# Folding the router and label-adapter weights: router product built directly in row layout, label sum moved from PE and ScalarE to VectorE

A Trainium2 kernel in raw Bass, reviewed for correctness before it was run.

## The reference

~~~python
import numpy as np
import jax
import jax.numpy as jnp
def _softmax(x, axis=-1):
    return jax.nn.softmax(x, axis=axis)
def _gelu(x):
    return jax.nn.gelu(x, approximate=True)
def _silu(x):
    return jax.nn.silu(x)
def _sigmoid(x):
    return jax.nn.sigmoid(x)
def _layernorm(x, axis=-1, eps=1e-05):
    m = jnp.mean(x, axis=axis, keepdims=True)
    v = jnp.var(x, axis=axis, keepdims=True)
    return (x - m) / jnp.sqrt(v + eps)
def _scatter_add(tgt, idx, src, axis=0):
    return tgt.at[idx].add(src)
def _segment_sum(src, seg, n):
    return jax.ops.segment_sum(src, seg, n)
kernel_name = 'mk_adaln_attn_ffn_d1_seqx_r8_f1234f'
def setup_inputs(seed: int=0):
    np.random.seed(seed)
    _w = jnp.asarray
    def _rec_inputs():
        import jax
        import jax.numpy as jnp
        _rk = jax.random.key(seed)
        x = -0.000125 + 0.9999 * jax.random.normal(jax.random.fold_in(_rk, 1), (32, 32, 512), jnp.float32)
        _lenS = 32 - jax.random.randint(jax.random.fold_in(_rk, 7), (32,), 0, max(1, 32 // 4) + 1, jnp.int32)
        _lenS2 = 32 - jax.random.randint(jax.random.fold_in(_rk, 8), (32,), 0, max(1, 32 // 4) + 1, jnp.int32)
        itok_B_0_23 = jax.random.randint(jax.random.fold_in(_rk, 11), (32,), 0, 24, jnp.int32)
        itok_B_0_2 = jax.random.randint(jax.random.fold_in(_rk, 12), (32,), 0, 3, jnp.int32)
        return (x, itok_B_0_23, itok_B_0_2)
    x, itok_B_0_23, itok_B_0_2 = _rec_inputs()
    def _L0_cond_setup():
        import jax, jax.numpy as jnp
        import numpy as np
        R = 16
        ALPHA = 32
        SCALING = ALPHA / R
        SLOTS = 32
        IN_F = 512
        OUT_F = 512
        B, T = (8, 128)
        key = jax.random.key(seed)
        k1, k2, k3, k4, k5, k6 = jax.random.split(key, 6)
        x = jax.random.normal(k1, (B, T, IN_F), dtype=jnp.float32)
        adapter_mapping = jax.random.randint(k2, (B,), 0, SLOTS, dtype=jnp.int32)
        W = jax.random.normal(k3, (OUT_F, IN_F), dtype=jnp.float32) * 0.02
        b = jax.random.normal(k4, (OUT_F,), dtype=jnp.float32) * 0.02
        lora_As = jax.random.normal(k5, (SLOTS, IN_F, R), dtype=jnp.float32) * 0.02
        lora_Bs = jax.random.normal(k6, (SLOTS, R, OUT_F), dtype=jnp.float32) * 0.02
        return {'x': x, 'adapter_mapping': adapter_mapping, 'W': W, 'b': b, 'lora_As': lora_As, 'lora_Bs': lora_Bs}
    _L0_cond_all = _L0_cond_setup()
    _L0_cond_in = {k: v for k, v in _L0_cond_all.items() if k in ('W', 'b', 'lora_As', 'lora_Bs')}
    del _L0_cond_all
    def _L0_attn_setup():
        import jax, jax.numpy as jnp
        import numpy as np
        D_IN = 512
        D_OUT = 512
        HEADS = 32
        KV_GROUPS = 8
        HEAD_DIM = D_OUT // HEADS
        GROUP_SIZE = HEADS // KV_GROUPS
        CONTEXT_LEN = 512
        ROPE_BASE = 10000.0
        BATCH, TOKENS = (1, 256)
        def _rope_tables(context_length, head_dim, theta_base):
            inv_freq = 1.0 / theta_base ** (np.arange(0, head_dim, 2)[:head_dim // 2].astype(np.float32) / head_dim)
            pos = np.arange(context_length, dtype=np.float32)
            angles = pos[:, None] * inv_freq[None, :]
            angles = np.concatenate([angles, angles], axis=1)
            return (jnp.asarray(np.cos(angles), jnp.float32), jnp.asarray(np.sin(angles), jnp.float32))
        def _apply_rope(x, cos, sin):
            hd = x.shape[-1]
            x1, x2 = (x[..., :hd // 2], x[..., hd // 2:])
            rotated = jnp.concatenate([-x2, x1], axis=-1)
            return x * cos + rotated * sin
        key = jax.random.key(seed)
        kx, kq, kk, kv, ko = jax.random.split(key, 5)
        s = 0.02
        x = jax.random.normal(kx, (BATCH, TOKENS, D_IN), jnp.float32)
        Wq = jax.random.normal(kq, (D_IN, D_OUT), jnp.float32) * s
        Wk = jax.random.normal(kk, (D_IN, KV_GROUPS * HEAD_DIM), jnp.float32) * s
        Wv = jax.random.normal(kv, (D_IN, KV_GROUPS * HEAD_DIM), jnp.float32) * s
        Wo = jax.random.normal(ko, (D_OUT, D_OUT), jnp.float32) * s
        cos, sin = _rope_tables(CONTEXT_LEN, HEAD_DIM, ROPE_BASE)
        return {'x': x, 'Wq': Wq, 'Wk': Wk, 'Wv': Wv, 'Wo': Wo, 'cos': cos, 'sin': sin}
    _L0_attn_all = _L0_attn_setup()
    _L0_attn_in = {k: v for k, v in _L0_attn_all.items() if k in ('Wq', 'Wk', 'Wv', 'Wo', 'cos', 'sin')}
    del _L0_attn_all
    def _L0_cond2_setup():
        import jax, jax.numpy as jnp
        import numpy as np
        B, S, D_IN, D_OUT = (4, 256, 512, 512)
        R, NUM_LABELERS = (32, 5)
        LORA_SCALING = 16 / 32
        key = jax.random.key(seed)
        k1, k2, k3, k4, k5 = jax.random.split(key, 5)
        x = jax.random.normal(k1, (B, S, D_IN), dtype=jnp.float32)
        labeler_index = jax.random.randint(k2, (B,), 0, NUM_LABELERS, dtype=jnp.int64)
        W = jax.random.normal(k3, (D_OUT, D_IN), dtype=jnp.float32) * 0.02
        lora_A = jax.random.normal(k4, (NUM_LABELERS, D_IN, R), dtype=jnp.float32) * 0.02
        lora_B_w = jax.random.normal(k5, (D_OUT, R), dtype=jnp.float32) * 0.02
        return {'x': x, 'labeler_index': labeler_index, 'W': W, 'lora_A': lora_A, 'lora_B_w': lora_B_w}
    _L0_cond2_all = _L0_cond2_setup()
    _L0_cond2_in = {k: v for k, v in _L0_cond2_all.items() if k in ('W', 'lora_A', 'lora_B_w')}
    del _L0_cond2_all
    def _L0_ffn_setup():
        import jax, jax.numpy as jnp
        import numpy as np
        LORA_SCALE = 16.0 / jnp.sqrt(16.0)
        TOP_K = 2
        key = jax.random.key(seed)
        k1, k2, k3, k4 = jax.random.split(key, 4)
        B_, S, D, O, E, R = (4, 256, 512, 512, 4, 16)
        x = jax.random.normal(k1, (B_, S, D), dtype=jnp.float32)
        router_w = jax.random.normal(k2, (E, D), dtype=jnp.float32) * 0.02
        A = jax.random.normal(k3, (E, R, D), dtype=jnp.float32) * 0.02
        B = jax.random.normal(k4, (O,), dtype=jnp.float32)
        B = jax.random.normal(k4, (E, O, R), dtype=jnp.float32) * 0.02
        return {'x': x, 'router_w': router_w, 'A': A, 'B': B}
    _L0_ffn_all = _L0_ffn_setup()
    _L0_ffn_in = {k: v for k, v in _L0_ffn_all.items() if k in ('router_w', 'A', 'B')}
    del _L0_ffn_all
    return {'x': x, 'itok_B_0_23': itok_B_0_23, 'itok_B_0_2': itok_B_0_2, 'L0_cond_W': _L0_cond_in['W'], 'L0_cond_b': _L0_cond_in['b'], 'L0_cond_lora_As': _L0_cond_in['lora_As'], 'L0_cond_lora_Bs': _L0_cond_in['lora_Bs'], 'L0_attn_Wq': _L0_attn_in['Wq'], 'L0_attn_Wk': _L0_attn_in['Wk'], 'L0_attn_Wv': _L0_attn_in['Wv'], 'L0_attn_Wo': _L0_attn_in['Wo'], 'L0_attn_cos': _L0_attn_in['cos'], 'L0_attn_sin': _L0_attn_in['sin'], 'L0_cond2_W': _L0_cond2_in['W'], 'L0_cond2_lora_A': _L0_cond2_in['lora_A'], 'L0_cond2_lora_B_w': _L0_cond2_in['lora_B_w'], 'L0_ffn_router_w': _L0_ffn_in['router_w'], 'L0_ffn_A': _L0_ffn_in['A'], 'L0_ffn_B': _L0_ffn_in['B']}
def reference(x, itok_B_0_23, itok_B_0_2, L0_cond_W, L0_cond_b, L0_cond_lora_As, L0_cond_lora_Bs, L0_attn_Wq, L0_attn_Wk, L0_attn_Wv, L0_attn_Wo, L0_attn_cos, L0_attn_sin, L0_cond2_W, L0_cond2_lora_A, L0_cond2_lora_B_w, L0_ffn_router_w, L0_ffn_A, L0_ffn_B):
    import jax
    import jax.numpy as jnp
    def _L0_cond_ref(x, adapter_mapping, W, b, lora_As, lora_Bs):
        import jax, jax.numpy as jnp
        import numpy as np
        R = 16
        ALPHA = 32
        SCALING = ALPHA / R
        SLOTS = 32
        IN_F = 512
        OUT_F = 512
        B, T = (8, 128)
        base_out = jnp.einsum('bti,oi->bto', x, W) + b
        A = lora_As[adapter_mapping]
        Bm = lora_Bs[adapter_mapping]
        lora_h = jnp.einsum('bti,bir->btr', x, A)
        lora_out = jnp.einsum('btr,bro->bto', lora_h, Bm)
        return base_out + lora_out * SCALING
    def _L0_attn_ref(x, Wq, Wk, Wv, Wo, cos, sin):
        import jax, jax.numpy as jnp
        import numpy as np
        D_IN = 512
        D_OUT = 512
        HEADS = 32
        KV_GROUPS = 8
        HEAD_DIM = D_OUT // HEADS
        GROUP_SIZE = HEADS // KV_GROUPS
        CONTEXT_LEN = 512
        ROPE_BASE = 10000.0
        BATCH, TOKENS = (1, 256)
        def _rope_tables(context_length, head_dim, theta_base):
            inv_freq = 1.0 / theta_base ** (np.arange(0, head_dim, 2)[:head_dim // 2].astype(np.float32) / head_dim)
            pos = np.arange(context_length, dtype=np.float32)
            angles = pos[:, None] * inv_freq[None, :]
            angles = np.concatenate([angles, angles], axis=1)
            return (jnp.asarray(np.cos(angles), jnp.float32), jnp.asarray(np.sin(angles), jnp.float32))
        def _apply_rope(x, cos, sin):
            hd = x.shape[-1]
            x1, x2 = (x[..., :hd // 2], x[..., hd // 2:])
            rotated = jnp.concatenate([-x2, x1], axis=-1)
            return x * cos + rotated * sin
        B, T, _ = x.shape
        q = (x @ Wq).reshape(B, T, HEADS, HEAD_DIM).transpose(0, 2, 1, 3)
        k = (x @ Wk).reshape(B, T, KV_GROUPS, HEAD_DIM).transpose(0, 2, 1, 3)
        v = (x @ Wv).reshape(B, T, KV_GROUPS, HEAD_DIM).transpose(0, 2, 1, 3)
        cos_t, sin_t = (cos[:T], sin[:T])
        q = _apply_rope(q, cos_t, sin_t)
        k = _apply_rope(k, cos_t, sin_t)
        qg = q.reshape(B, KV_GROUPS, GROUP_SIZE, T, HEAD_DIM)
        scores = jnp.einsum('bgptd,bgsd->bgpts', qg, k)
        causal = jnp.triu(jnp.ones((T, T), bool), k=1)
        scores = jnp.where(causal, -jnp.inf, scores)
        weights = jax.nn.softmax(scores / jnp.sqrt(jnp.float32(HEAD_DIM)), axis=-1)
        ctx = jnp.einsum('bgpts,bgsd->bgptd', weights, v)
        ctx = ctx.reshape(B, HEADS, T, HEAD_DIM).transpose(0, 2, 1, 3).reshape(B, T, D_OUT)
        return ctx @ Wo
    def _L0_cond2_ref(x, labeler_index, W, lora_A, lora_B_w):
        import jax, jax.numpy as jnp
        import numpy as np
        B, S, D_IN, D_OUT = (4, 256, 512, 512)
        R, NUM_LABELERS = (32, 5)
        LORA_SCALING = 16 / 32
        base = jnp.einsum('bsi,oi->bso', x, W)
        labelers_A = lora_A[labeler_index]
        low = jnp.einsum('bsi,bir->bsr', x, labelers_A)
        delta = jnp.einsum('bsr,or->bso', low, lora_B_w) * LORA_SCALING
        return base + delta
    def _L0_ffn_ref(x, router_w, A, B):
        import jax, jax.numpy as jnp
        import numpy as np
        LORA_SCALE = 16.0 / jnp.sqrt(16.0)
        TOP_K = 2
        D = x.shape[-1]
        flat = x.reshape(-1, D)
        logits = flat @ router_w.T
        topk_vals, topk_idx = jax.lax.top_k(logits, TOP_K)
        sparse = jnp.full_like(logits, -jnp.inf)
        rows = jnp.arange(logits.shape[0])[:, None]
        sparse = sparse.at[rows, topk_idx].set(topk_vals)
        gates = jax.nn.softmax(sparse, axis=-1)
        mid = jnp.einsum('tf,erf->ter', flat, A)
        all_deltas = jnp.einsum('ter,eor->teo', mid, B) * LORA_SCALE
        delta = jnp.einsum('te,teo->to', gates, all_deltas)
        return delta.reshape(*x.shape[:-1], -1)
    x = x + _L0_attn_ref(_L0_cond_ref(x, itok_B_0_23, L0_cond_W, L0_cond_b, L0_cond_lora_As, L0_cond_lora_Bs), L0_attn_Wq, L0_attn_Wk, L0_attn_Wv, L0_attn_Wo, L0_attn_cos, L0_attn_sin)
    x = x + _L0_ffn_ref(_L0_cond2_ref(x, itok_B_0_2, L0_cond2_W, L0_cond2_lora_A, L0_cond2_lora_B_w), L0_ffn_router_w, L0_ffn_A, L0_ffn_B)
    return x
_drawn_inputs = setup_inputs
def setup_inputs(seed=0):
    import zlib
    import numpy as np
    out = dict(_drawn_inputs(seed))
    spreads = {}
    factors = {'L0_cond_b': 8.0,
     'L0_cond_lora_As': 8.0,
     'L0_cond_lora_Bs': 8.0,
     'L0_attn_Wq': 8.0,
     'L0_attn_Wk': 8.0,
     'L0_attn_cos': 8.0,
     'L0_attn_sin': 8.0,
     'L0_cond2_lora_A': 7.624,
     'L0_cond2_lora_B_w': 7.707}
    for name, (base, spread) in spreads.items():
        noise = np.random.default_rng([zlib.crc32(name.encode()), seed]).standard_normal(out[name].shape)
        drawn = base * np.exp(spread * noise) if base else spread * noise
        out[name] = jnp.asarray(drawn.astype(out[name].dtype))
    for name, factor in factors.items():
        out[name] = (out[name] * factor).astype(out[name].dtype)
    return out
~~~

## The kernel before

This version passed the check below.

Parts that the change does not touch are left out, as marked.

~~~python
from contextlib import ExitStack
import numpy as np
import concourse.bass as bass
from concourse import mybir
F32 = mybir.dt.float32
F32R = mybir.dt.float32r
I32 = mybir.dt.int32
ALU = mybir.AluOpType
ACT = mybir.ActivationFunctionType
AX = mybir.AxisListType
P = 128
B, T, D = 32, 32, 512
KT = D // P
G = 4
SEQ = B // G
TOK = SEQ * T
TT = TOK // P
HD, NG, PH = 16, 8, 4
R1, R2 = 16, 32
SLOTS, LABELS = 32, 5
E, R = 4, 16
EW = E * R + E
PAIRS = SEQ // 2
NEG = -3.0e38
STEPS = 9
POOL_SLOTS, ACT_SLOTS = 3, 2
C_ID, C_SEL, C_CAUSAL, C_KG, C_SLOT, C_LABEL, C_TRI, C_SIGN, C_N = 0, 128, 384, 416, 420, 428, 432, 464, 465
M_CS, M_BIAS, M_SMALL = 0, 2 * T, 2 * T + KT
M_N = M_SMALL + C_N - C_CAUSAL
# ... lines 30 to 49 left out
def program(nc, xt, xn, idt, wt, wq, wkv, wo, w2, mix_in, small_in, lA, lB, consts, out):
    ctx = ExitStack()
    with ctx:
        def sb(name, shape, dt=F32):
            return ctx.enter_context(nc.sbuf_tensor(name, shape, dt))
        def sem(name):
            return ctx.enter_context(nc.semaphore(name))
        K = sb("K", [P, C_CAUSAL])
        mix = sb("mixed", [P, M_N])
        ids = sb("ids", [1, 2, B], I32)
        Wn = sb("Wn", [P, KT, D])
        W2 = Wn
        WT = [sb(f"WT{i}", [P, KT, D], F32R) for i in "hl"]
        Wqn = sb("Wqn", [P, KT, D])
# ... lines 64 to 67 left out
        BT = [sb("BTh", [P, D], F32R),
              sb("BTl", [P, D], F32R)]
        RL = sb("RL", [P, LABELS, KT, EW])
        RS = sb("RS", [P, SEQ, KT, EW])
# ... lines 72 to 76 left out
        yS = [sb(f"yT{i}", [P, KT, TOK], F32R) for i in "hl"]
        qx = sb("qx", [P, PH, TOK])
        kx = sb("kx", [P, TOK])
        kv = sb("kv", [P, 2, TOK])
        qkc = sb("qkc", [P, PH + 1, TOK])
        qks = sb("qks", [P, PH + 1, TOK])
        sin2 = sb("sin2", [P, T])
        qr = sb("qr", [P, SEQ, PH, T])
        kr = sb("kr", [P, TOK])
        Kbd = sb("Kbd", [P, SEQ, NG // 2, T])
        Vbd = sb("Vbd", [P, SEQ, 2, 2 * HD])
        sm = sb("sm", [P, 2, 2 * NG, T])
        C4 = sm[:].rearrange("p i a b -> p (i a b)")[:, 0:4 * EW].rearrange("p (l n) -> p l n", l=4)
        mx = sb("mx", [P, PAIRS, 2 * NG])
        ex = sb("ex", [P, PAIRS, 2 * NG, T])
        su = sb("su", [P, PAIRS, 2 * NG])
        ri = sb("ri", [P, PAIRS, 2 * NG])
        PT = sb("PT", [P, 2, 4, P])
        RTT = PT[0:EW].rearrange("p i s n -> p (i s n)")[:, 0:D]
        cT = [sb(f"cT{i}", [P, PH, SEQ, T], F32R) for i in "hl"]
        xres = sb("xres", [P, TT, D])
        x1 = sb("x1", [P, 2, TT, D])
        xG = [x1[:, i].rearrange("p t (k n) -> p (t k) n", k=2) for i in range(2)]
        early = x1[:].rearrange("p a t d -> p (a t d)")
        RAT = early[:, W_RAT:W_BW].rearrange("p (c n) -> p c n", c=KT)
        Bw4 = early[:, W_BW:W_A2T].rearrange("p (c m) -> p c m", c=KT)
        A2T = early[:, W_A2T:W_BT].rearrange("p (i k m) -> p i k m", i=2, k=KT)
        Btn = RS[:].rearrange("p s k n -> p (s k n)")[:, 0:D]
        x1T = sb("x1T", [P, TT, KT, P])
        Wkvn = x1T[:].rearrange("p t (k n) m -> p (t k) n m", n=2)
        still = sb("still", [P, P])
        mid = sb("mid", [P, TT, EW])
        m1 = sb("m1", [P, TT])
        lm = sb("lm", [P, TT, E])
        above = sb("above", [P, TT, E, 2, E])
        rk = sb("rk", [P, TT, E])
        le = sb("le", [P, TT, E])
        gw = sb("gw", [P, TT, E])
        gs = sb("gs", [P, TT])
        gr = sb("gr", [P, TT])
        mg = sb("mg", [P, TT, 2, E * R])
        mgT = sb("mgT", [P, TT, P], F32R)
        bank = [ctx.enter_context(nc.psum_tensor(f"bank{i}", [P, 512], F32)) for i in range(8)]
        FR, SMALL, SC, YB, ZB, XB = bank[0:2], bank[2], bank[3:5], bank[5], bank[6], bank[7]
        d_ids, d_K, d_mix, d_kv, d_o, d_w2, d_small, d_bt, d_xres, d_rs, d_slot_pool, d_slot_act = map(
            sem, "d_ids d_K d_mix d_kv d_o d_w2 d_small d_bt d_xres d_rs d_slot_pool d_slot_act".split())
        d_W = [sem(f"d_W{k}") for k in range(KT)]
        d_q = [sem(f"d_q{k}") for k in range(2)]
        d_x = [[sem(f"d_x{i}{h}") for h in range(2)] for i in range(3)]
        d_out = [sem(f"d_out{i}") for i in range(2)]
        d_slot = [sem(f"d_slot{i}") for i in range(2)]
        RTT_ps, RTT_sb, C4_ps, C4_sb, RL_ps, RL_sb, BT_h, zeroed, signed, blank = map(
            sem, "RTT_ps RTT_sb C4_ps C4_sb RL_ps RL_sb BT_h zeroed signed blank".split())
        WT_h, WT_l, Wq_h, Wq_l, Wkv_h, Wkv_l, Wo_h, Wo_l, BT_l, xT_h, xT_l, yT_h, yT_l, cT_l = map(
            sem, "WT_h WT_l Wq_h Wq_l Wkv_h Wkv_l Wo_h Wo_l BT_l xT_h xT_l yT_h yT_l cT_l".split())
        h_ps, h_sb, y_half, y_ps, q_ps, q_sb, kv_ps, kv_sb, kx_sb, k_sin, q_sin, k_cos, q_cos = map(
            sem, "h_ps h_sb y_half y_ps q_ps q_sb kv_ps kv_sb kx_sb k_sin q_sin k_cos q_cos".split())
        k_rope, q_rope, kbd_sb, vs_ps, vbd_sb = map(sem, "k_rope q_rope kbd_sb vs_ps vbd_sb".split())
        sc_ps, masked, maxed, shifted, exped, summed, recip, normed, pt_ps, pt_sb, ctx_ps, ctx_sb = map(
            sem, "sc_ps masked maxed shifted exped summed recip normed pt_ps pt_sb ctx_ps ctx_sb".split())
        wo_ps, x1_sb, x1T_ps, x1T_sb, mid_ps, mid_sb = map(
            sem, "wo_ps x1_sb x1T_ps x1T_sb mid_ps mid_sb".split())
        g_step, g_exp, g_mid, mgT_ps, mgT_h, mgT_l, dl_ps, fin_sb = map(
            sem, "g_step g_exp g_mid mgT_ps mgT_h mgT_l dl_ps fin_sb".split())
        ident = K[:, C_ID:C_ID + P]
        COS, SIN = mix[:, M_CS:M_CS + T], mix[:, M_CS + T:M_CS + 2 * T]
        bias = mix[:, M_BIAS:M_BIAS + KT]
        def small(col, n):
            return mix[:, M_SMALL + col - C_CAUSAL:M_SMALL + col - C_CAUSAL + n]
        def flat(ap):
            return ap.rearrange("p a b -> p (a b)")
        def load_slots(eng, g, seqs, arrived):
# ... lines 149 to 156 left out
        def _(sp):
# ... lines 158 to 165 left out
            def load_labels(g):
                if g:
                    sp.wait_ge(mid_ps, TT * g)
                else:
                    sp.wait_ge(RL_sb, KT)
                    sp.wait_ge(BT_l, 1)
                for s in range(SEQ):
                    label = sp.value_load(ids[0:1, 1, g * SEQ + s:g * SEQ + s + 1], min_val=0, max_val=LABELS - 1)
                    sp.dma_start(RS[:, s].rearrange("p k n -> p (k n)"),
                                 RL[:, bass.ds(label, 1)].rearrange("p a k n -> p (a k n)")).then_inc(d_rs, 16)
            def load_xres():
                for t in range(TT):
# ... lines 178 to 189 left out
            def load_constants():
                sp.dma_start(K[:], consts[:, 0:C_CAUSAL]).then_inc(d_K, 16)
            def load_mix():
                sp.dma_start(mix[:], mix_in).then_inc(d_mix, 16)
# ... lines 194 to 198 left out
            def load_w2():
                sp.wait_ge(WT_l, KT)
                sp.dma_start(W2[:], w2).then_inc(d_w2, 16)
            def load_small():
                sp.dma_start(early[:, 0:W_BT], small_in[:, 0:W_BT]).then_inc(d_small, 16)
# ... lines 204 to 245 left out
        def _(act):
            def load_w(k):
                act.dma_start(Wn[:, k], wt[k]).then_inc(d_W[k], 16)
            def load_wq(i):
                act.dma_start(Wqn[:, 2 * i:2 * i + 2], wq[:, 2 * i:2 * i + 2]).then_inc(d_q[i], 16)
            def first_slot(i):
                act.wait_ge(d_ids, 16)
                load_slots(act, 0, [POOL_SLOTS + i], d_slot_act)
            def copy(dst, src):
                return nc.scalar.copy(dst, src)
            def load_exp():
                act.wait_ge(zeroed, 1)
                nc.scalar.activation(gs[:], gr[:], ACT.Exp)
            def x_high(g, h):
                act.wait_ge(d_x[g % 3][h], 16 * (g // 3 + 1))
                if g:
                    act.wait_ge(y_ps, 2 * g)
                copy(flat(xT[0][:, 2 * h:2 * h + 2]), flat(xF[g % 3][:, 2 * h:2 * h + 2])).then_inc(xT_h, 1)
            def w_high(k):
                act.wait_ge(d_W[k], 16)
                copy(WT[0][:, k], Wn[:, k]).then_inc(WT_h, 1)
            def wq_high(c):
                act.wait_ge(d_q[c // 2], 16)
                copy(flat(Wq[0][:, c]), Wqn[:, c]).then_inc(Wq_h, 1)
            def wkv_high(i):
                act.wait_ge(d_kv, 16)
                copy(Wkv[0][:, 2 * i:2 * i + 2], Wkvn[:, 2 * i:2 * i + 2]).then_inc(Wkv_h, 1)
            def wo_high(h):
                act.wait_ge(d_o, 16)
                copy(Wo[0][:, h], Won[:, h]).then_inc(Wo_h, 1)
            def y_high(g, h):
                if g == 0:
                    act.wait_ge(d_mix, 16)
                act.wait_ge(y_ps, 2 * g + h + 1)
                for c in (2 * h, 2 * h + 1):
                    nc.scalar.activation(yS[0][:, c, :], FR[h][:, (c % 2) * TOK:(c % 2 + 1) * TOK], ACT.Identity,
                                         bias=bias[:, c:c + 1]).then_inc(yT_h, 1)
            def swap(dst, src):
                for r in range(0, P, 32):
                    i = copy(dst[r:r + 32], src[r ^ 32:(r ^ 32) + 32])
                return i
            def q_swap(g, h):
                act.wait_ge(q_ps, 2 * g + h + 1)
                swap(flat(qx[:, 2 * h:2 * h + 2]), FR[h][:]).then_inc(q_sb, 1)
            def kv_copy(g):
                act.wait_ge(kv_ps, g + 1)
                copy(flat(kv[:]), SMALL[:]).then_inc(kv_sb, 1)
            def k_swap(g):
                swap(kx[:], SMALL[:, 0:TOK]).then_inc(kx_sb, 1)
            def v_copy(g):
                act.wait_ge(vs_ps, g + 1)
                copy(Vbd[:].rearrange("p s h n -> p (s h n)"), SMALL[:]).then_inc(vbd_sb, 1)
            def rtt_copy():
                act.wait_ge(RTT_ps, 1)
                copy(RTT, YB[0:EW]).then_inc(RTT_sb, 1)
            def b_high():
                act.wait_ge(d_bt, 16)
                nc.scalar.mul(BT[0][:], Btn, 4.0).then_inc(BT_h, 1)
            def rl_copy(k, src):
                act.wait_ge(RL_ps, k + 1)
                copy(RL[:, :, k], src[:, 0:LABELS * EW].rearrange("p (l n) -> p l n", l=LABELS)).then_inc(RL_sb, 1)
            def exp(g, j):
                act.wait_ge(shifted, PAIRS * g + j + 1)
                nc.scalar.activation(flat(ex[:, j]), flat(sm[:, j % 2]), ACT.Exp, scale=HD ** -0.5).then_inc(exped, 1)
            def pt_copy(g, j, src):
                act.wait_ge(pt_ps, PAIRS * g + j + 1)
                copy(flat(PT[:, j % 2]), src[:]).then_inc(pt_sb, 1)
            def ctx_high(g, r, src):
                act.wait_ge(ctx_ps, 2 * g + r + 1)
                copy(cT[0][:, :, 4 * r:4 * r + 4, :].rearrange("p h s t -> p s h t"),
                     src[:].rearrange("p (s h t) -> p s h t", s=4, h=PH)).then_inc(ctx_sb, 1)
            def x1_cols(src):
                act.wait_ge(x1T_ps, 1)
                copy(flat(x1T[:, 0]), src[:]).then_inc(x1T_sb, 1)
            def last_cols(half, src):
                act.wait_ge(x1T_ps, TT + half)
                copy(flat(x1T[:, 1, 2 * half:2 * half + 2]), src[:, 0:D // 2]).then_inc(x1T_sb, 1)
            def gate_exp(g, ts, n=0):
                act.wait_ge(g_step, STEPS * (g + n) + 4)
                nc.scalar.activation(flat(le[:, ts]), flat(lm[:, ts]), ACT.Exp).then_inc(g_exp, 1)
            def mgT_copy(g, ts, src):
                act.wait_ge(mgT_ps, TT * g + ts.stop)
                copy(mgT[:, ts], src[:, 2 * P:4 * P].rearrange("p (t n) -> p t n", t=TT)[:, ts]).then_inc(mgT_h, ts.stop - ts.start)
            load_w(0)
            load_w(1)
# ... lines 331 to 333 left out
            x_high(0, 0)
            w_high(0)
            first_slot(1)
            w_high(1)
            x_high(0, 1)
            w_high(2)
            load_wq(0)
            w_high(3)
            load_wq(1)
            wq_high(0)
            wq_high(1)
            wq_high(2)
            wq_high(3)
            wkv_high(0)
            wkv_high(1)
            y_high(0, 0)
            y_high(0, 1)
            x_high(1, 0)
            rtt_copy()
            x_high(1, 1)
            q_swap(0, 0)
            q_swap(0, 1)
            kv_copy(0)
            b_high()
            k_swap(0)
            rl_copy(0, ZB)
            wo_high(0)
            wo_high(1)
            rl_copy(1, YB)
            v_copy(0)
            rl_copy(2, XB)
            exp(0, 0)
            wo_high(2)
            y_high(1, 0)
            y_high(1, 1)
            x_high(2, 0)
            x_high(2, 1)
            rl_copy(3, ZB)
            exp(0, 1)
            exp(0, 2)
            kv_copy(1)
            k_swap(1)
            wo_high(3)
            q_swap(1, 0)
            exp(0, 3)
            pt_copy(0, 0, ZB)
            pt_copy(0, 1, YB)
            q_swap(1, 1)
            pt_copy(0, 2, YB)
            ctx_high(0, 0, ZB)
            pt_copy(0, 3, XB)
            exp(1, 0)
            ctx_high(0, 1, ZB)
            v_copy(1)
            y_high(2, 0)
            exp(1, 1)
# ... lines 390 to 446 left out
        def _(pool):
            def norm(g, j):
                pool.wait_ge(recip, PAIRS * g + j + 1)
                nc.gpsimd.tensor_tensor(ex[:, j], ex[:, j],
                                        ri[:, j, :, None].broadcast_to((P, 2 * NG, T)), ALU.mult).then_inc(normed, 1)
            def shift(g, j):
                pool.wait_ge(maxed, PAIRS * g + j + 1)
                nc.gpsimd.tensor_tensor(sm[:, j % 2], sm[:, j % 2], mx[:, j, :, None].broadcast_to((P, 2 * NG, T)),
                                        ALU.subtract).then_inc(shifted, 1)
            def k_times_cos(g):
# ... lines 457 to 459 left out
                nc.gpsimd.tensor_tensor(qkc[:, PH].rearrange("p (s t) -> p s t", t=T), kv[:, 0].rearrange("p (s t) -> p s t", t=T),
                                        COS[:, None, :].broadcast_to((P, SEQ, T)), ALU.mult).then_inc(k_cos, 1)
            def k_times_sin(g):
                if g == 0:
                    pool.wait_ge(signed, 1)
                pool.wait_ge(kx_sb, g + 1)
                nc.gpsimd.tensor_tensor(qks[:, PH].rearrange("p (s t) -> p s t", t=T), kx[:].rearrange("p (s t) -> p s t", t=T),
                                        sin2[:, None, :].broadcast_to((P, SEQ, T)), ALU.mult).then_inc(k_sin, 1)
            def k_sum(g):
                pool.wait_ge(k_sin, g + 1)
                pool.wait_ge(k_cos, g + 1)
                nc.gpsimd.tensor_tensor(kr[:], qkc[:, PH], qks[:, PH], ALU.add).then_inc(k_rope, 1)
            def q_sum(g, h):
                pool.wait_ge(q_sin, 2 * g + h + 1)
                pool.wait_ge(q_cos, 2 * g + h + 1)
                s = slice(2 * h, 2 * h + 2)
                nc.gpsimd.tensor_tensor(qr[:, :, s, :].rearrange("p s h t -> p h s t"),
                                        qkc[:, s].rearrange("p h (s t) -> p h s t", t=T),
                                        qks[:, s].rearrange("p h (s t) -> p h s t", t=T), ALU.add).then_inc(q_rope, 1)
            def k_blocks(g, r):
                pool.wait_ge(k_rope, g + 1)
                nc.gpsimd.tensor_tensor(Kbd[:, 4 * r:4 * r + 4],
                                        kr[:, 4 * T * r:4 * T * (r + 1)].rearrange("p (s t) -> p s t", t=T)[:, :, None].broadcast_to((P, 4, NG // 2, T)),
                                        small(C_KG, NG // 2)[:, None, :, None].broadcast_to((P, 4, NG // 2, T)), ALU.mult).then_inc(kbd_sb, 1)
            def first_slots():
                pool.wait_ge(d_ids, 16)
# ... lines 486 to 548 left out
        def _(dve):
            V = nc.vector
            def x_low(g, h):
                dve.wait_ge(xT_h, 2 * g + h + 1)
                V.tensor_tensor(flat(xT[1][:, 2 * h:2 * h + 2]), flat(xF[g % 3][:, 2 * h:2 * h + 2]),
                                flat(xT[0][:, 2 * h:2 * h + 2].bitcast(F32)), ALU.subtract).then_inc(xT_l, 1)
            def w_low(k):
                dve.wait_ge(WT_h, k + 1)
                V.tensor_tensor(WT[1][:, k], Wn[:, k], WT[0][:, k].bitcast(F32), ALU.subtract).then_inc(WT_l, 1)
            def y_low(g, h):
                dve.wait_ge(yT_h, KT * g + 2 * h + 2)
                for c in (2 * h, 2 * h + 1):
                    V.scalar_tensor_tensor(out=yS[1][:, c], in0=FR[h][:, (c % 2) * TOK:(c % 2 + 1) * TOK], scalar=bias[:, c:c + 1],
                                           in1=yS[0][:, c].bitcast(F32), op0=ALU.add, op1=ALU.subtract).then_inc(yT_l, 1)
            def wq_low(c):
                dve.wait_ge(Wq_h, c + 1)
                V.tensor_tensor(flat(Wq[1][:, c]), Wqn[:, c], flat(Wq[0][:, c].bitcast(F32)), ALU.subtract).then_inc(Wq_l, 1)
            def wkv_low(i):
                dve.wait_ge(Wkv_h, i + 1)
                V.tensor_tensor(Wkv[1][:, 2 * i:2 * i + 2], Wkvn[:, 2 * i:2 * i + 2], Wkv[0][:, 2 * i:2 * i + 2].bitcast(F32),
                                ALU.subtract).then_inc(Wkv_l, 1)
            def wo_low(h):
                dve.wait_ge(Wo_h, h + 1)
                V.tensor_tensor(Wo[1][:, h], Won[:, h], Wo[0][:, h].bitcast(F32), ALU.subtract).then_inc(Wo_l, 1)
            def sine_sign():
                dve.wait_ge(d_mix, 16)
                V.tensor_tensor(sin2[:], SIN, small(C_SIGN, 1).broadcast_to((P, T)), ALU.mult).then_inc(signed, 1)
            def c4_blocks():
                dve.wait_ge(C4_ps, 1)
                V.tensor_tensor(C4, XB[:, None, 0:EW].broadcast_to((P, 4, EW)),
                                small(C_LABEL, 4)[:, :, None].broadcast_to((P, 4, EW)), ALU.mult).then_inc(C4_sb, 1)
            def b_low():
                dve.wait_ge(BT_h, 1)
                V.scalar_tensor_tensor(out=BT[1][:], in0=Btn, scalar=4.0, in1=BT[0][:].bitcast(F32),
                                       op0=ALU.mult, op1=ALU.subtract).then_inc(BT_l, 1)
            def ctx_low(g, r, src):
                dve.wait_ge(ctx_sb, 2 * g + r + 1)
                V.tensor_tensor(cT[1][:, :, 4 * r:4 * r + 4, :].rearrange("p h s t -> p s h t"),
                                src[:].rearrange("p (s h t) -> p s h t", s=4, h=PH),
                                cT[0][:, :, 4 * r:4 * r + 4, :].bitcast(F32).rearrange("p h s t -> p s h t"),
                                ALU.subtract).then_inc(cT_l, 1)
            def adapter_mask(g):
                if g == 0:
                    dve.wait_ge(d_mix, 16)
                dve.wait_ge(h_ps, g + 1)
                V.tensor_tensor(hT[:].rearrange("p (q e t) -> p q e t", e=2, t=T),
                                SMALL[:, 0:2 * T].rearrange("p (e t) -> p e t", e=2)[:, None].broadcast_to((P, SEQ // 2, 2, T)),
                                small(C_SLOT, SEQ).rearrange("p (q e) -> p q e", e=2)[:, :, :, None].broadcast_to((P, SEQ // 2, 2, T)),
                                ALU.mult).then_inc(h_sb, 1)
            def mask(g, j):
# ... lines 599 to 601 left out
                V.tensor_tensor(sm[:, j % 2], SC[j % 2][:].rearrange("p (a s) -> p a s", s=T),
                                small(C_CAUSAL, T)[:, None].broadcast_to((P, 2 * NG, T)), ALU.add).then_inc(masked, 1)
            def top(g, j):
                dve.wait_ge(masked, PAIRS * g + j + 1)
                V.tensor_reduce(mx[:, j], sm[:, j % 2], AX.X, ALU.max).then_inc(maxed, 1)
            def sums(g, j):
                dve.wait_ge(exped, PAIRS * g + j + 1)
                V.tensor_reduce(su[:, j], ex[:, j], AX.X, ALU.add).then_inc(summed, 1)
                dve.wait_ge(summed, PAIRS * g + j + 1)
                V.reciprocal(ri[:, j], su[:, j]).then_inc(recip, 1)
            def q_cosine(g, h):
# ... lines 613 to 616 left out
                V.tensor_tensor(qkc[:, s].rearrange("p h (s t) -> p (h s) t", t=T), FR[h][:].rearrange("p (a t) -> p a t", t=T),
                                COS[:, None, :].broadcast_to((P, 2 * SEQ, T)), ALU.mult).then_inc(q_cos, 1)
            def q_sine(g, h):
                s = slice(2 * h, 2 * h + 2)
# ... lines 621 to 623 left out
                else:
                    dve.wait_ge(signed, 1)
                V.tensor_tensor(qks[:, s].rearrange("p h (s t) -> p (h s) t", t=T), qx[:, s].rearrange("p h (s t) -> p (h s) t", t=T),
                                sin2[:, None, :].broadcast_to((P, 2 * SEQ, T)), ALU.mult).then_inc(q_sin, 1)
            def residual(g, t, src):
                dve.wait_ge(wo_ps, TT * g + t + 1)
                if g >= 2:
                    dve.wait_ge(d_out[g % 2], 16 * TT * (g // 2))
                if g < G - 1:
                    V.tensor_tensor(x1[:, g % 2, t], src[:], flat(xF[g % 3][:, 2 * t:2 * t + 2]), ALU.add).then_inc(x1_sb, 1)
                else:
                    dve.wait_ge(d_xres, 16 * TT)
                    V.tensor_tensor(x1[:, g % 2, t], src[:], xres[:, t], ALU.add).then_inc(x1_sb, 1)
            def last_residual(half, src):
                dve.wait_ge(wo_ps, TT * G + half)
                cols = slice(D // 2 * half, D // 2 * (half + 1))
                V.tensor_tensor(x1[:, 1, 1, cols], src[:, 0:D // 2], xres[:, 1, cols], ALU.add).then_inc(x1_sb, 1)
            def gate_step(ins):
                ins.then_inc(g_step, 1)
            def gate_rank(g, ts, src, n=0):
                nt = ts.stop - ts.start
                dve.wait_ge(mid_ps, TT * g + ts.stop)
                V.tensor_copy(mid[:, ts], src[:, 0:2 * P].rearrange("p (t n) -> p t n", t=TT)[:, ts, 0:EW]).then_inc(mid_sb, 1)
                dve.wait_ge(mid_sb, g + n + 1)
                lg = mid[:, ts, E * R:EW]
# ... lines 649 to 657 left out
                dve.wait_ge(g_step, STEPS * (g + n) + 5)
                gate_step(V.tensor_reduce(rk[:, ts], above[:, ts].rearrange("p t e c j -> p t e (c j)"), AX.X, ALU.add))
            def gate_weigh(g, ts, n=0):
                dve.wait_ge(g_step, STEPS * (g + n) + 6)
# ... lines 662 to 664 left out
                dve.wait_ge(g_step, STEPS * (g + n) + 7)
                gate_step(V.tensor_reduce(gs[:, ts], gw[:, ts], AX.X, ALU.add))
                dve.wait_ge(g_step, STEPS * (g + n) + 8)
                gate_step(V.reciprocal(gr[:, ts], gs[:, ts]))
            def gate_rows(g, t, n=0):
                dve.wait_ge(g_step, STEPS * (g + n) + 9)
                for i in range(2):
                    V.scalar_tensor_tensor(out=mg[:, t, i].rearrange("p (e r) -> p e r", e=E),
                                           in0=mid[:, t, 0:E * R].rearrange("p (e r) -> p e r", e=E), scalar=gr[:, t:t + 1],
                                           in1=gw[:, t, :, None].broadcast_to((P, E, R)), op0=ALU.mult,
                                           op1=ALU.mult).then_inc(g_mid, 1)
            def mgT_low(g, ts, src):
# ... lines 677 to 679 left out
            def finish(g, t, src):
                dve.wait_ge(dl_ps, TT * g + t + 1)
                V.tensor_tensor(x1[:, g % 2, t], src[:], x1[:, g % 2, t], ALU.add).then_inc(fin_sb, 1)
            V.memset(still[:], 0.0).then_inc(blank, 1)
            V.memset(gr[:], 0.0).then_inc(zeroed, 1)
            x_low(0, 0)
            w_low(0)
            w_low(1)
            x_low(0, 1)
            w_low(2)
            w_low(3)
            sine_sign()
            adapter_mask(0)
            wq_low(0)
            wq_low(1)
            wq_low(2)
            wq_low(3)
            wkv_low(0)
            wkv_low(1)
            y_low(0, 0)
            y_low(0, 1)
            c4_blocks()
            x_low(1, 0)
            q_cosine(0, 0)
            x_low(1, 1)
            q_sine(0, 0)
            q_sine(0, 1)
            q_cosine(0, 1)
            mask(0, 0)
            top(0, 0)
            b_low()
            adapter_mask(1)
            sums(0, 0)
            mask(0, 1)
            top(0, 1)
            y_low(1, 0)
            y_low(1, 1)
            mask(0, 2)
            top(0, 2)
            sums(0, 1)
            x_low(2, 0)
# ... lines 721 to 834 left out
        def _(pe):
            def mm(dst, lhsT, rhs, start, stop):
                return nc.tensor.matmul(dst, lhsT, rhs, start=start, stop=stop)
            def mm3(dst, lhsT, rhs, start, stop):
# ... lines 839 to 841 left out
            def keep_clock(n, dst):
                pe.wait_ge(blank, 1)
                for _ in range(n):
                    mm(dst[:, 0:P], still[:], still[:], True, True)
            def tr(dst, src, n=P):
                return nc.tensor.transpose(dst, src, ident[0:n, 0:n])
            def adapter_in(g):
# ... lines 849 to 861 left out
                i.then_inc(h_ps, 1)
            def y_product(c, k, u, r, first=False):
                nc.tensor.matmul(FR[c // 2][:, (c % 2) * TOK:(c % 2 + 1) * TOK], WT[u][:, k, P * c:P * (c + 1)], xT[r][:, k],
                                 start=first, stop=False, skip_group_check=True)
# ... lines 866 to 884 left out
            def y_adapter(g, h):
# ... lines 886 to 889 left out
                for n in range(2):
                    for e in ((1, 0) if h else (0, 1)):
                        rows, b = slice(P // 2 * e, P // 2 * (e + 1)), e ^ h
                        i = nc.tensor.matmul(FR[b][:, n * TOK + P * e:n * TOK + P * (e + 1)],
                                             B1[g % 2][rows, P * (2 * b + n):P * (2 * b + n + 1)], hT[rows, P * e:P * (e + 1)],
                                             start=False, stop=True, skip_group_check=True)
                        if h and n:
                            i.then_inc(y_ps, 1)
# ... lines 898 to 907 left out
                    i.then_inc(q_ps, 1)
            def kv_tile(g, n):
                if g == 0:
                    pe.wait_ge(Wkv_l, 2)
                pe.wait_ge(yT_l, KT * (g + 1))
                for c in range(KT):
                    i = mm3(SMALL[:, TOK * n:TOK * (n + 1)], [w[:, c, n] for w in Wkv], [z[:, c] for z in yS], c == 0, c == KT - 1)
                if n:
                    i.then_inc(kv_ps, 1)
            def v_spread(g):
                if g == 0:
                    pe.wait_ge(d_K, 16)
                pe.wait_ge(kx_sb, g + 1)
                for s in range(SEQ):
                    for a in range(4):
                        i = mm(SMALL[T * a:T * (a + 1), 64 * s:64 * (s + 1)], kv[:, 1, T * s:T * (s + 1)],
                               K[:, C_SEL + 64 * a:C_SEL + 64 * (a + 1)], True, True)
                i.then_inc(vs_ps, 1)
            def fold_router():
                pe.wait_ge(d_small, 16)
                pe.wait_ge(d_w2, 16)
                for c in range(KT):
                    i = mm(YB[0:EW], RAT[:, c], W2[:, c], c == 0, c == KT - 1)
                i.then_inc(RTT_ps, 1)
            def fold_label_b():
                for c in range(KT):
                    i = mm(XB[:, 0:EW], Bw4[:, c], RAT[:, c], c == 0, c == KT - 1)
                i.then_inc(C4_ps, 1)
            def fold_labels(k, dst):
                pe.wait_ge(RTT_sb, 1)
                pe.wait_ge(C4_sb, 1)
                pe.wait_ge(d_K, 16)
                if k == 3:
                    pe.wait_ge(RL_sb, 1)
                mm(dst[:, 0:LABELS * EW], RTT[:, P * k:P * (k + 1)], ident[0:EW, None, 0:EW].broadcast_to((EW, LABELS, EW)), True, False)
                mm(dst[:, 0:4 * EW], A2T[:, 0, k], C4.rearrange("p l n -> p (l n)"), False, False)
                mm(dst[:, 4 * EW:LABELS * EW], A2T[:, 1, k], C4[:, 3], False, True).then_inc(RL_ps, 1)
            def scores(g, r):
                pe.wait_ge(q_rope, 2 * g + 2)
                if g or r:
                    pe.wait_ge(masked, PAIRS * g + 2 * r)
                pe.wait_ge(kbd_sb, 2 * g + r + 1)
                for s in range(4):
                    for i in range(2):
                        rows = slice(P // 2 * i, P // 2 * (i + 1))
                        m = mm(SC[i][:, P * s:P * (s + 1)], qr[rows, 4 * r + s].rearrange("p h t -> p (h t)"),
                               Kbd[rows, 4 * r + s].rearrange("p g t -> p (g t)"), True, True)
                        if s == 3:
                            m.then_inc(sc_ps, 1)
            def p_transposes(g, j, dst):
                if g == 0 and j < 2:
                    pe.wait_ge(RL_sb, KT)
                if 0 < g < G - 1 and j >= 2:
                    pe.wait_ge(fin_sb, TT * g)
                pe.wait_ge(normed, PAIRS * g + j + 1)
                for s in range(4):
                    i = tr(dst[:, P * s:P * (s + 1)], flat(ex[:, j])[:, P * s:P * (s + 1)])
                i.then_inc(pt_ps, 1)
            def context(g, r, dst):
# ... lines 967 to 970 left out
                for s in range(4):
                    for q in range(NG // 2):
                        half, rows = q // 2, slice(2 * T * (q % 2), 2 * T * (q % 2 + 1))
                        i = mm(dst[2 * HD * q:2 * HD * (q + 1), P * s:P * (s + 1)], Vbd[rows, 4 * r + s, half],
                               PT[rows, half, s], True, True)
                i.then_inc(ctx_ps, 1)
            def project(g, o, dst):
# ... lines 978 to 1009 left out
            def mid_logits(g, t, dst):
# ... lines 1011 to 1015 left out
                for k in range(KT):
                    for s in range(4):
                        cols = xG[g % 2][:, k, P * t + T * s:P * t + T * (s + 1)] if g < G - 1 else x1T[:, t, k, T * s:T * (s + 1)]
                        i = mm(dst[T * s:T * (s + 1), P * t:P * t + EW], cols, RS[:, 4 * t + s, k], k == 0, k == KT - 1)
                i.then_inc(mid_ps, 1)
            def mid_transpose(g, t, dst):
                pe.wait_ge(g_mid, 2 * (TT * g + t + 1))
                tr(dst[:, P * (TT + t):P * (TT + t + 1)], flat(mg[:, t])).then_inc(mgT_ps, 1)
            def delta(g, half, dst):
                pe.wait_ge(mgT_l, TT * (g + 1))
                if g == 0:
                    pe.wait_ge(BT_l, 1)
                for k in range(2):
                    for u in range(2):
                        i = mm(dst[:, TOK * k:TOK * (k + 1)], BT[u][:, P * (2 * half + k):P * (2 * half + k + 1)],
                               flat(mgT[:]), u == 0, u == 1)
                i.then_inc(dl_ps, 1)
            def delta_rows(t, dst):
                pe.wait_ge(mgT_l, TT * (G - 1) + t + 1)
                mm(dst[:], mgT[:, t], BT[0][:], True, False)
                mm(dst[:], mgT[:, t], BT[1][:], False, True).then_inc(dl_ps, 1)
            keep_clock(10, ZB)
            y_first(0)
            y_first(1)
            y_first_low(0)
            y_first(2)
            y_first_low(1)
            y_first(3)
            y_first_low(2)
            y_first_low(3)
            adapter_in(0)
            y_adapter(0, 0)
            y_adapter(0, 1)
            keep_clock(6, ZB)
            q_tile(0, 2)
            q_tile(0, 0)
            q_tile(0, 1)
            q_tile(0, 3)
            kv_tile(0, 0)
            kv_tile(0, 1)
            fold_router()
            fold_label_b()
            y_base(1, 0)
            fold_labels(0, ZB)
            fold_labels(1, YB)
            fold_labels(2, XB)
            fold_labels(3, ZB)
            v_spread(0)
            scores(0, 0)
            adapter_in(1)
            y_base(1, 2)
            y_base(1, 1)
            y_base(1, 3)
            y_adapter(1, 0)
            y_adapter(1, 1)
            scores(0, 1)
            kv_tile(1, 0)
            kv_tile(1, 1)
            q_tile(1, 0)
# ... lines 1075 to 1180 left out
def kernel(**inputs):
# ... lines 1182 to 1189 left out
    bw4 = np.tile(tiles(bw), (1, 1, 4)).reshape(P, -1)
    a2t = np.concatenate([a2[i:i + 4].transpose(0, 2, 1).reshape(4 * R2, D) for i in range(2)], 1)
    bt = np.tile(fB.transpose(0, 2, 1).reshape(E * R, D), (2, 1))
# ... lines 1193 to 1211 left out
    for name, v in laid:
        arrays[name] = np.ascontiguousarray(v)
        args.append(nc.dram_tensor(name, arrays[name].shape, mybir.dt.from_np(arrays[name].dtype), kind="ExternalInput").ap())
    args.append(nc.dram_tensor("out", (G, P, KT * TOK), F32, kind="ExternalOutput").ap())
# ... lines 1216 to 1222 left out
~~~

## The change

The router weight folded through `W2` is now produced directly in the `[P, KT, EW]` layout that `RL` needs, by four groups of matmuls with `W2` as the stationary operand. ScalarE copies it once to `W2R`. The identity matmul that broadcast it over the five labels is gone. A VectorE `label_sum` instead adds `W2R` to the label products while it evacuates them from PSUM, which replaces ScalarE's four `rl_copy` calls and shortens PE's fold.

~~~diff
--- before.py
+++ after.py
@@ -91,9 +91,9 @@
         ex = sb("ex", [P, PAIRS, 2 * NG, T])
         su = sb("su", [P, PAIRS, 2 * NG])
         ri = sb("ri", [P, PAIRS, 2 * NG])
         PT = sb("PT", [P, 2, 4, P])
-        RTT = PT[0:EW].rearrange("p i s n -> p (i s n)")[:, 0:D]
+        W2R = PT[:].rearrange("p i s n -> p (i s n)")[:, 0:KT * EW].rearrange("p (k n) -> p k n", k=KT)
         cT = [sb(f"cT{i}", [P, PH, SEQ, T], F32R) for i in "hl"]
         xres = sb("xres", [P, TT, D])
         x1 = sb("x1", [P, 2, TT, D])
         xG = [x1[:, i].rearrange("p t (k n) -> p (t k) n", k=2) for i in range(2)]
@@ -124,10 +124,10 @@
         d_q = [sem(f"d_q{k}") for k in range(2)]
         d_x = [[sem(f"d_x{i}{h}") for h in range(2)] for i in range(3)]
         d_out = [sem(f"d_out{i}") for i in range(2)]
         d_slot = [sem(f"d_slot{i}") for i in range(2)]
-        RTT_ps, RTT_sb, C4_ps, C4_sb, RL_ps, RL_sb, BT_h, zeroed, signed, blank = map(
-            sem, "RTT_ps RTT_sb C4_ps C4_sb RL_ps RL_sb BT_h zeroed signed blank".split())
+        W2R_ps, W2R_sb, C4_ps, C4_sb, RL_ps, RL_sb, BT_h, zeroed, signed, blank = map(
+            sem, "W2R_ps W2R_sb C4_ps C4_sb RL_ps RL_sb BT_h zeroed signed blank".split())
         WT_h, WT_l, Wq_h, Wq_l, Wkv_h, Wkv_l, Wo_h, Wo_l, BT_l, xT_h, xT_l, yT_h, yT_l, cT_l = map(
             sem, "WT_h WT_l Wq_h Wq_l Wkv_h Wkv_l Wo_h Wo_l BT_l xT_h xT_l yT_h yT_l cT_l".split())
         h_ps, h_sb, y_half, y_ps, q_ps, q_sb, kv_ps, kv_sb, kx_sb, k_sin, q_sin, k_cos, q_cos = map(
             sem, "h_ps h_sb y_half y_ps q_ps q_sb kv_ps kv_sb kx_sb k_sin q_sin k_cos q_cos".split())
@@ -294,17 +294,14 @@
                 swap(kx[:], SMALL[:, 0:TOK]).then_inc(kx_sb, 1)
             def v_copy(g):
                 act.wait_ge(vs_ps, g + 1)
                 copy(Vbd[:].rearrange("p s h n -> p (s h n)"), SMALL[:]).then_inc(vbd_sb, 1)
-            def rtt_copy():
-                act.wait_ge(RTT_ps, 1)
-                copy(RTT, YB[0:EW]).then_inc(RTT_sb, 1)
+            def w2r_copy():
+                act.wait_ge(W2R_ps, 1)
+                copy(flat(W2R), YB[:, 0:KT * EW]).then_inc(W2R_sb, 1)
             def b_high():
                 act.wait_ge(d_bt, 16)
                 nc.scalar.mul(BT[0][:], Btn, 4.0).then_inc(BT_h, 1)
-            def rl_copy(k, src):
-                act.wait_ge(RL_ps, k + 1)
-                copy(RL[:, :, k], src[:, 0:LABELS * EW].rearrange("p (l n) -> p l n", l=LABELS)).then_inc(RL_sb, 1)
             def exp(g, j):
                 act.wait_ge(shifted, PAIRS * g + j + 1)
                 nc.scalar.activation(flat(ex[:, j]), flat(sm[:, j % 2]), ACT.Exp, scale=HD ** -0.5).then_inc(exped, 1)
             def pt_copy(g, j, src):
@@ -348,28 +345,24 @@
             wkv_high(1)
             y_high(0, 0)
             y_high(0, 1)
             x_high(1, 0)
-            rtt_copy()
+            w2r_copy()
             x_high(1, 1)
             q_swap(0, 0)
             q_swap(0, 1)
             kv_copy(0)
             b_high()
             k_swap(0)
-            rl_copy(0, ZB)
             wo_high(0)
             wo_high(1)
-            rl_copy(1, YB)
             v_copy(0)
-            rl_copy(2, XB)
             exp(0, 0)
             wo_high(2)
             y_high(1, 0)
             y_high(1, 1)
             x_high(2, 0)
             x_high(2, 1)
-            rl_copy(3, ZB)
             exp(0, 1)
             exp(0, 2)
             kv_copy(1)
             k_swap(1)
@@ -576,8 +569,13 @@
             def c4_blocks():
                 dve.wait_ge(C4_ps, 1)
                 V.tensor_tensor(C4, XB[:, None, 0:EW].broadcast_to((P, 4, EW)),
                                 small(C_LABEL, 4)[:, :, None].broadcast_to((P, 4, EW)), ALU.mult).then_inc(C4_sb, 1)
+            def label_sum(k, src):
+                dve.wait_ge(W2R_sb, 1)
+                dve.wait_ge(RL_ps, k + 1)
+                V.tensor_tensor(RL[:, :, k], src[:, 0:LABELS * EW].rearrange("p (l n) -> p l n", l=LABELS),
+                                W2R[:, k, None].broadcast_to((P, LABELS, EW)), ALU.add).then_inc(RL_sb, 1)
             def b_low():
                 dve.wait_ge(BT_h, 1)
                 V.scalar_tensor_tensor(out=BT[1][:], in0=Btn, scalar=4.0, in1=BT[0][:].bitcast(F32),
                                        op0=ALU.mult, op1=ALU.subtract).then_inc(BT_l, 1)
@@ -698,8 +696,12 @@
             wkv_low(1)
             y_low(0, 0)
             y_low(0, 1)
             c4_blocks()
+            label_sum(0, ZB)
+            label_sum(1, YB)
+            label_sum(2, XB)
+            label_sum(3, ZB)
             x_low(1, 0)
             q_cosine(0, 0)
             x_low(1, 1)
             q_sine(0, 0)
@@ -922,27 +924,27 @@
                     for a in range(4):
                         i = mm(SMALL[T * a:T * (a + 1), 64 * s:64 * (s + 1)], kv[:, 1, T * s:T * (s + 1)],
                                K[:, C_SEL + 64 * a:C_SEL + 64 * (a + 1)], True, True)
                 i.then_inc(vs_ps, 1)
-            def fold_router():
+            def fold_router(k):
                 pe.wait_ge(d_small, 16)
                 pe.wait_ge(d_w2, 16)
                 for c in range(KT):
-                    i = mm(YB[0:EW], RAT[:, c], W2[:, c], c == 0, c == KT - 1)
-                i.then_inc(RTT_ps, 1)
+                    i = mm(YB[:, EW * k:EW * (k + 1)], W2[:, c, P * k:P * (k + 1)], RAT[:, c], c == 0, c == KT - 1)
+                if k == KT - 1:
+                    i.then_inc(W2R_ps, 1)
             def fold_label_b():
                 for c in range(KT):
                     i = mm(XB[:, 0:EW], Bw4[:, c], RAT[:, c], c == 0, c == KT - 1)
                 i.then_inc(C4_ps, 1)
             def fold_labels(k, dst):
-                pe.wait_ge(RTT_sb, 1)
                 pe.wait_ge(C4_sb, 1)
-                pe.wait_ge(d_K, 16)
+                if k == 1:
+                    pe.wait_ge(W2R_sb, 1)
                 if k == 3:
                     pe.wait_ge(RL_sb, 1)
-                mm(dst[:, 0:LABELS * EW], RTT[:, P * k:P * (k + 1)], ident[0:EW, None, 0:EW].broadcast_to((EW, LABELS, EW)), True, False)
-                mm(dst[:, 0:4 * EW], A2T[:, 0, k], C4.rearrange("p l n -> p (l n)"), False, False)
-                mm(dst[:, 4 * EW:LABELS * EW], A2T[:, 1, k], C4[:, 3], False, True).then_inc(RL_ps, 1)
+                mm(dst[:, 0:4 * EW], A2T[:, 0, k], C4.rearrange("p l n -> p (l n)"), True, True)
+                mm(dst[:, 4 * EW:LABELS * EW], A2T[:, 1, k], C4[:, 3], True, True).then_inc(RL_ps, 1)
             def scores(g, r):
                 pe.wait_ge(q_rope, 2 * g + 2)
                 if g or r:
                     pe.wait_ge(masked, PAIRS * g + 2 * r)
@@ -1052,9 +1054,12 @@
             q_tile(0, 1)
             q_tile(0, 3)
             kv_tile(0, 0)
             kv_tile(0, 1)
-            fold_router()
+            fold_router(0)
+            fold_router(1)
+            fold_router(2)
+            fold_router(3)
             fold_label_b()
             y_base(1, 0)
             fold_labels(0, ZB)
             fold_labels(1, YB)
~~~

## The check

The check is the build for the chip, then a run in the instruction-level simulator with its race detector on. The run must end, and the outputs must be finite and agree with the reference within bounds. The ways it can end:

A. it passes
B. a data race: two accesses to the same memory (SBUF, PSUM or DRAM) that nothing orders, a PSUM bank conflict among them
C. a semaphore race: a wait that different increments can meet, or an increment or clear that is not ordered with a wait and can change what the wait sees
D. deadlock or hang: instructions wait on each other for ever, whether the build finds the cycle, the simulator stops, or the run times out
E. NaN or inf turns up in an output or on the way
F. wrong values: finite, but they differ from the reference by more than the check allows
G. a read of memory that was never written or still holds another tile's data, or an access out of bounds
H. the build refuses the kernel: no space, an operand or instruction that the hardware rules do not allow, or a check of the builder such as low-precision accumulation
I. the chip stops the program with an error

## The review, before the run

**Least trusted place: the position of `label_sum` in the VectorE stream.**

VectorE now runs `c4_blocks()`, `label_sum(0, ZB)` to `label_sum(3, ZB)`, `x_low(1, 0)`, `q_cosine(0, 0)`, `x_low(1, 1)`. PE keeps `fold_label_b()`, `y_base(1, 0)`, `fold_labels(0, ZB)` and the other three folds. Each engine executes its own stream in order.

- `label_sum(0)` holds VectorE at `dve.wait_ge(RL_ps, k + 1)`, so it needs `RL_ps` = 1. Only `fold_labels` increments `RL_ps`, and its first call stands behind `y_base(1, 0)`.
- `y_base(1, 0)` builds group 1's y in `FR`, as `y_product` and `y_high` show (`FR[c // 2]`, `FR[h]`). The `q_tile(0, ...)` results are still there, and `q_cosine(0, 0)` reads all of `FR[0]`. PE may not overwrite that bank before `q_cos` reaches 1. The body of `y_base` is not shown, but the earlier version passed the race detector, so some wait must order this overwrite after `q_cosine(0, 0)`.
- `y_base(1, 0)` also multiplies by group 1's `xT`. Its low half comes from `x_low(1, 0)` and `x_low(1, 1)`, which raise `xT_l` to 3 and 4.
- All of these VectorE instructions now stand behind the four `label_sum` calls.

The cycle is: `label_sum(0)` waits for `fold_labels(0)`, which is behind `y_base(1, 0)`, which waits for `q_cosine(0, 0)` and group 1's `x_low`, which are behind `label_sum(0)`. `RL_ps` stays 0 and `q_cos` stays 0.

The old code had no such cycle. `rl_copy` ran on ScalarE, where `rl_copy(0, ZB)` came after `x_high(1, 1)` and `q_swap(0, 0)`. VectorE went straight from `c4_blocks` to `x_low(1, 0)`. ScalarE cannot break the new cycle: `x_high(1, *)`, `w2r_copy` and `q_swap(0, *)` can all finish, and the missing increments belong to VectorE. `fold_labels(0)` before `y_base(1, 0)`, or `label_sum` after group 0's q work and group 1's `x_low`, would avoid it.

**Checked and found safe**

- Algebra: `W2[:, c, P*k:P*(k+1)]` transposed times `RAT[:, c]`, summed over c, is the transpose of the old `RTT` slice for k. Adding it to every label equals the old identity broadcast.
- Shapes: `YB` holds 4 × 68 = 272 columns and `ZB` holds 5 × 68 = 340, both under 512. `W2R[:, k, None]` broadcasts from `[P, 1, EW]` to `[P, 5, EW]`.
- Accumulation flags: the page "PSUM — Partial Sum Buffer" states that a first matmul clears written-bits across its bank but leaves data in place. Each group in `YB`, and each of the two single matmuls in `fold_labels`, is complete before the next starts, so no partial sum is lost.
- `YB` reuse: `fold_labels(1)` waits for `W2R_sb` before overwriting what `w2r_copy` reads.
- `XB` reuse: `fold_labels` waits for `C4_sb` after `c4_blocks` read it.
- `ZB` reuse: `fold_labels(3)` waits for `RL_sb` ≥ 1.
- `W2R` inside `PT`: `pt_copy(0, 0)` waits for `pt_ps`, and its transpose waits for `RL_sb` ≥ `KT`, so all four sums have read it.
- `C4` inside `sm`: the score matmuls follow the folds on PE, and `mask(0, 0)` follows `label_sum(3)`.
- Counts: `W2R_ps` rises once, at k = 3. `RL_ps` and `RL_sb` would each reach 4, and `load_labels` expects `RL_sb` to do so.
- The dropped `d_K` wait: `fold_labels` no longer reads `ident`, and `v_spread(0)` still waits for `d_K`.
- Operands: `label_sum` has one PSUM input and one SBUF input. The arithmetic is fp32.

**Chances:** A 2%, B 1%, C 0.5%, D 94.5%, E 0.3%, F 0.7%, G 0.3%, H 0.6%, I 0.1%.

Forecast: D

## The result

The version deadlocked.

~~~text
DeadlockException: Deadlock detected!
simulate(): machine quiescent with 13 timeline(s) still parked — deadlock:
  core 0 I-1123: parked on SemWait { wait: SyncWait { sync_type: semaphore, id: 168, ant_name: Some("vs_ps"), wait_mode: sem_ge_imm, wait_value: Some(1), wait_reg: None }, receive_overhead_ns: 8 }
  core 0 I-1125: parked on DeviceAcquire { device: Engine { engine: Activation, component: WAIT_STAGE }, role: OTHER, parts: DeviceParts { mask: 65535, mode: 0 } }
  core 0 I-1127: parked on DeviceAcquire { device: Engine { engine: Activation, component: WAIT_STAGE }, role: OTHER, parts: DeviceParts { mask: 65535, mode: 0 } }
  core 0 I-1129: parked on DeviceAcquire { device: Engine { engine: Activation, component: WAIT_STAGE }, role: OTHER, parts: DeviceParts { mask: 65535, mode: 0 } }
  core 0 I-1130: parked on DeviceAcquire { device: Engine { engine: Activation, component: WAIT_STAGE }, role: OTHER, parts: DeviceParts { mask: 65535, mode: 0 } }
  core 0 I-1132: parked on DeviceAcquire { device: Engine { engine: Activation, component: WAIT_STAGE }, role: OTHER, parts: DeviceParts { mask: 65535, mode: 0 } }
  core 0 I-1133: parked on DeviceAcquire { device: Engine { engine: Activation, component: WAIT_STAGE }, role: OTHER, parts: DeviceParts { mask: 65535, mode: 0 } }
  core 0 I-1135: parked on DeviceAcquire { device: Engine { engine: Activation, component: WAIT_STAGE }, role: OTHER, parts: DeviceParts { mask: 65535, mode: 0 } }
  core 0 I-1367: parked on SemWait { wait: SyncWait { sync_type: semaphore, id: 162, ant_name: Some("q_sin"), wait_mode: sem_ge_imm, wait_value: Some(1), wait_reg: None }, receive_overhead_ns: 8 }
  core 0 I-1543: parked on SemWait { wait: SyncWait { sync_type: semaphore, id: 132, ant_name: Some("RL_ps"), wait_mode: sem_ge_imm, wait_value: Some(1), wait_reg: None }, receive_overhead_ns: 7 }
  core 0 I-1545: parked on DeviceAcquire { device: Engine { engine: DVE, component: WAIT_STAGE }, role: OTHER, parts: DeviceParts { mask: 65535, mode: 0 } }
  core 0 I-2198: parked on SemWait { wait: SyncWait { sync_type: semaphore, id: 148, ant_name: Some("xT_l"), wait_mode: sem_ge_imm, wait_value: Some(4), wait_reg: None }, receive_overhead_ns: 12 }
  core 0 I-358: parked on SemWait { wait: SyncWait { sync_type: semaphore, id: 152, ant_name: Some("h_ps"), wait_mode: sem_ge_imm, wait_value: Some(2), wait_reg: None }, receive_overhead_ns: 0 }
  Core 0: PE waits for DVE, DVE waits for PE.
[cut]
~~~

## The repair

A later version passed the same check. Against the failing version:

~~~diff
--- before.py
+++ after.py
@@ -691,28 +691,28 @@
             wq_low(0)
             wq_low(1)
             wq_low(2)
             wq_low(3)
             wkv_low(0)
             wkv_low(1)
             y_low(0, 0)
             y_low(0, 1)
             c4_blocks()
-            label_sum(0, ZB)
-            label_sum(1, YB)
-            label_sum(2, XB)
-            label_sum(3, ZB)
             x_low(1, 0)
             q_cosine(0, 0)
             x_low(1, 1)
             q_sine(0, 0)
             q_sine(0, 1)
             q_cosine(0, 1)
+            label_sum(0, ZB)
+            label_sum(1, YB)
+            label_sum(2, XB)
+            label_sum(3, ZB)
             mask(0, 0)
             top(0, 0)
             b_low()
             adapter_mask(1)
             sums(0, 0)
             mask(0, 1)
             top(0, 1)
             y_low(1, 0)
             y_low(1, 1)
~~~

## Which parts matter

Each of these was run through the same check:

- only the part of the repair at lines 700 to 703 (from `label_sum(0, ZB)`) of the failing version: deadlocked, as before
- only the part of the repair at lines 710 to 710 (from `mask(0, 0)`) of the failing version: deadlocked, as before

## Why

**The fault.** The change put four `label_sum` calls into VectorE's stream between `c4_blocks()` and `x_low(1, 0)`, and left PE's order as it was. Each engine runs its own stream in order.

VectorE's order in the failing version is: `c4_blocks()`, `label_sum(0, ZB)` to `label_sum(3, ZB)`, `x_low(1, 0)`, `q_cosine(0, 0)`, `x_low(1, 1)`.

PE's order is: `fold_label_b()`, `y_base(1, 0)`, `fold_labels(0, ZB)`, then the other folds.

**How the message arises.**

- `label_sum(0)` executes `dve.wait_ge(RL_ps, k + 1)`, which is `RL_ps` ≥ 1. Only `fold_labels` raises `RL_ps`, and its first call stands behind `y_base(1, 0)`. The tool shows this wait parked at value 1, with another instruction held in the DVE wait stage.
- PE is parked on `xT_l` ≥ 4. `x_low` raises `xT_l` once per call: 1 and 2 for group 0, 3 for `x_low(1, 0)`, 4 for `x_low(1, 1)`. Both group 1 calls stand behind `label_sum(0)`, so `xT_l` stays at 2.
- The body of `y_base` is not printed. With `RL_ps` still 0, PE cannot be past `fold_labels(0)`, and `y_base(1, 0)` is the only group 1 product before it. The parked wait of 4 therefore belongs to `y_base(1, 0)`.

So VectorE waits for PE at `RL_ps`, and PE waits for VectorE at `xT_l`. The tool says the same: "PE waits for DVE, DVE waits for PE."

The other parked waits follow from this cycle.

- `vs_ps` ≥ 1 is ScalarE's `v_copy(0)`, and `v_spread(0)` stands behind the folds on PE.
- `q_sin` ≥ 1 is GpSimd's `q_sum(0, 0)`, and `q_sine(0, 0)` stands behind `label_sum` on VectorE.
- `h_ps` ≥ 2 needs `adapter_in(1)`, which stands behind the folds.

The earlier version evacuated the folds with `rl_copy` on ScalarE. VectorE went from `c4_blocks()` straight to `x_low(1, 0)`, so `xT_l` could reach 4.

**The repair** moves the four calls to just after `q_cosine(0, 1)` and before `mask(0, 0)`. `x_low(1, 1)` now runs first, `y_base(1, 0)` proceeds, the folds raise `RL_ps`, and `label_sum` can run. This removes the cycle itself; no check is silenced.

It is one move, and both halves are needed.

- Inserting the calls before `mask(0, 0)` without deleting the early ones deadlocked. The early calls still hold VectorE before `x_low(1, 0)`.
- Deleting the early calls without inserting them later deadlocked too. No instruction then raises `RL_sb`, and `fold_labels(3)` has `pe.wait_ge(RL_sb, 1)`. The tool text of that run is not shown, so this is the reading from the code.

Neither half of the repair is idle.

**What is not settled.** Going by `y_product`, `y_base(1, 0)` overwrites a bank that `q_cosine(0, 0)` reads, so a wait on `q_cos` may also exist; the message shows only `xT_l`. Placing `label_sum` directly after `x_low(1, 1)` should also break the cycle, unless the unprinted body of `y_base` waits for a later VectorE call (not run). At least `label_sum(0)` must stay ahead of `mask(0, 0)`: `mask(0, 0)` reads what the score matmuls write, and these stand behind `fold_labels(3)`, which needs `RL_sb` ≥ 1.

## On a chip

A chip would hang as well, because neither semaphore can ever reach its value, whatever the timing. The Trainium skill's page "PSUM — Partial Sum Buffer" calls the VectorE queue strict FIFO and says TensorE's matmuls start and complete in program order, and its page "Debugging Trainium Hangs" lists an unsatisfiable set of semaphore waits as a cause of hangs. No chip run is shown.

## The review in hindsight

The review was right. The deciding step was to write out both in-order streams and see that the only source of `RL_ps` "is behind `y_base(1, 0)`", while the `x_low` calls that `y_base` needs "now stand behind the four `label_sum` calls".

Two points were weaker. The review put the `q_cosine(0, 0)` overwrite first, inferred because the body is unprinted; nothing shown refutes it, but the tool shows PE parked on `xT_l` ≥ 4, which the review gave second.

Its alternative remedy was wrong as worded: "`fold_labels(0)` before `y_base(1, 0)`". With only that fold moved, `label_sum(1)` would wait for `RL_ps` ≥ 2. `fold_labels(1)` would still be behind `y_base(1, 0)`, which would still wait for `x_low(1, 1)`. All four folds would have to go ahead of `y_base(1, 0)` (not run). Its other remedy, placing `label_sum` after the q work and `x_low`, is what the repair does.

## What to carry to other kernels

When work moves from one engine to another, write the receiving engine's stream next to the producer's and take each new wait in turn. List what the producer must finish before its increment, and check that none of it needs an instruction placed after the wait on the receiving engine. Do this for every call in a run of calls, because freeing the first wait does not free the second. Check the latest allowed position too: here `label_sum(0)` must come before `mask(0, 0)`.
